# A change to a kernel

A Trainium2 kernel in raw Bass. Each change is traced through the code before it is run; then its result is given, and at the end why.

## The inputs

The reference program's inputs, by name, type and shape:

~~~text
x: float32 [2, 512, 128]
cond_1024: float32 [2, 128]
mask_BxSxSx11_ik0: int32 [2, 512, 512, 11]
L0_cond_W_self: float32 [128, 256]
L0_cond_b_self: float32 [128]
L0_cond_w_bias: float32 [11]
L0_cond_b_bias: float32 []
L0_cond_Wq: float32 [2, 128, 128]
L0_cond_bq: float32 [2, 128]
L0_cond_Wk: float32 [2, 128, 128]
L0_cond_bk: float32 [2, 128]
L0_cond_Wout: float32 [2, 16, 8, 128]
L0_cond_bout: float32 [2, 128]
L1_cond_W_ada: float32 [128, 768]
L1_cond_b_ada: float32 [768]
L1_cond_scale1: float32 [128]
L1_cond_W_qkv: float32 [128, 384]
L1_cond_b_qkv: float32 [384]
L1_cond_W_out: float32 [128, 128]
L1_cond_b_out: float32 [128]
L1_cond_scale2: float32 [128]
L1_cond_W_ff1: float32 [128, 512]
L1_cond_b_ff1: float32 [512]
L1_cond_W_ff2: float32 [512, 128]
L1_cond_b_ff2: float32 [128]
L2_cond_Wm: float32 [128, 768]
L2_cond_bm: float32 [768]
L2_cond_Lam_re: float32 [32]
L2_cond_Lam_im: float32 [32]
L2_cond_B_re: float32 [32, 128]
L2_cond_B_im: float32 [32, 128]
L2_cond_C_re: float32 [128, 32]
L2_cond_C_im: float32 [128, 32]
L2_cond_D_diag: float32 [128]
L2_cond_log_step: float32 [32]
L2_cond_Wc: float32 [128, 256]
L2_cond_bc: float32 [256]
L2_cond_W1: float32 [128, 512]
L2_cond_b1: float32 [512]
L2_cond_W2: float32 [512, 128]
L2_cond_b2: float32 [128]
L3_cond_g1: float32 [128]
L3_cond_g2: float32 [128]
L3_cond_w_qkv: float32 [128, 384]
L3_cond_b_qkv: float32 [384]
L3_cond_w_ao: float32 [128, 128]
L3_cond_b_ao: float32 [128]
L3_cond_w_fc: float32 [128, 1024]
L3_cond_b_fc: float32 [1024]
L3_cond_w_fo: float32 [512, 128]
L3_cond_b_fo: float32 [128]
L3_cond_w_t1: float32 [128, 256]
L3_cond_b_t1: float32 [256]
L3_cond_w_t2: float32 [128, 512]
L3_cond_b_t2: float32 [512]
~~~

## The kernel

This version passes the check below. Parts that the changes do not touch are left out, as marked.

~~~python
from contextlib import ExitStack
import concourse.bass as bass
from concourse import mybir
F32 = mybir.dt.float32
BF16 = mybir.dt.bfloat16
I32 = mybir.dt.int32
ALU = mybir.AluOpType
ACT = mybir.ActivationFunctionType
X_AXIS = mybir.AxisListType.X
P = 128
B, T, D = 2, 512, 128
NB = T // P
# ... lines 13 to 17 left out
RC = HC * M0
RLAST = H0 * M0 - 2 * RC
D1 = D // H1
D3 = D // H3
PAD = 32
# ... lines 23 to 28 stand in the diff
ROUND12 = 1.5 * 2.0 ** 11
TWO_PI = 6.283185307179586
TURN = (6.28125, 0.0019350051879882812, 3.0199159819e-07)
W0 = dict(ident=P, ones=P, wsv=P, wsq=P, wq=2 * P, wk=2 * P, wo=2 * P, kmask0=H0 * M0, vmask0=NC0 * P,
          bself=1, bq0=2, bk0=2, bout0=2, cond=2)
# ... lines 34 to 40 left out
def build_program(nc, w0, w1, w2, w3, rows, xt_in, adj_in, out, q_scr, k_scr):
    with ExitStack() as ctx:
        sems = {}
        def sem(name):
            if name not in sems:
                sems[name] = ctx.enter_context(nc.semaphore(name))
            return sems[name]
        def sb(name, shape, dt=F32):
            return ctx.enter_context(nc.sbuf_tensor(name, shape, dt))
        def arena(name, words):
            return [sb(name, [P, words]), 0]
        def carve(a, shape, dt=F32):
            n = 1
            for k in shape[1:]:
                n *= k
            words = n if dt in (F32, I32) else n // 2
            v = a[0][0:shape[0], a[1]:a[1] + words]
            a[1] += words
            if dt is not F32:
                v = v.bitcast(dt)
            names = "abcd"[:len(shape) - 1]
            if len(names) > 1:
                v = v.rearrange(f"p ({' '.join(names)}) -> p {' '.join(names)}",
                                **{c: k for c, k in zip(names, shape[1:])})
            return v
        packed = {}
        tiles = {}
        for tag, spec in (("w0", W0), ("w1", W1), ("w2", W2), ("w3", W3), ("rw", ROWS)):
            n = sum(spec.values())
# ... lines 70 to 76 left out
        ident, ones = W("ident"), W("ones")
        attn = arena("attn", 23 * 1024)
        early = arena("early", 4 * 1024)
        mlp = arena("mlp", 4 * B * T)
        gT = carve(mlp, [P, 4, B * T])
# ... lines 82 to 121 left out
        X = sb("X", [P, NT, P])
# ... lines 123 to 134 left out
        attn[1] = 0
        v1 = carve(attn, [P, NT, H1, PAD])
# ... lines 137 to 143 left out
        rc1 = sb("rc1", [P, 2, H1])
        attn[1] = 0
        v3 = carve(attn, [P, NIT, NB, G3, PAD])
        qa = [carve(attn, [P, G3, T], BF16) for j in range(2)]
        ka = [carve(attn, [P, G3, T], BF16) for j in range(2)]
# ... lines 149 to 165 stand in the diff
        er = carve(attn, [P, T])
        ei = carve(attn, [P, T])
        tA = carve(attn, [P, T])
        tB = carve(attn, [P, T])
        uw = carve(attn, [P, T])
# ... lines 171 to 177 left out
        attn[1] = tail
        sg3 = carve(attn, [P, 2, T])
        PP = [ctx.enter_context(nc.psum_tensor(f"pp{j}", [P, 2, 512], F32)) for j in range(4)]
        def bank(k):
            return PP[k // 2][:, k % 2, :]
        block = ctx.enter_context(nc.Block())
        pe, dve, act, pool = nc.tensor, nc.vector, nc.scalar, nc.gpsimd
        def tile_cols(i):
            return slice(i * P, (i + 1) * P)
        def half(b):
            return slice(b * T, (b + 1) * T)
        def btiles(b):
            return slice(b * NB, (b + 1) * NB)
        @block.sync
        def _(sp):
            sp.dma_start(tiles["w0"][:, :], w0).then_inc(sem("ld_w0"), 16)
# ... lines 194 to 237 stand in the diff
                  .then_inc(sem("st_out"), 16)
            sp.wait_ge(sem("st_out"), 32)
        freed = {}
        def claim(eng, k, name, value):
# ... lines 242 to 245 left out
        def _(eng):
            def mm(o, l, r, start=True, stop=True):
                return pe.matmul(o, l, r, start=start, stop=stop)
            eng.wait_ge(sem("ld_w0"), 16)
            eng.wait_ge(sem("ld_xT"), 16)
            for b in range(B):
                claim(eng, 6 + b, "keep", b + 1)
                mm(bank(6 + b)[0:1, :], ones[:, 0:1], xT[:, half(b)]).then_inc(sem("rowsum"), 1)
            claim(eng, 5, "qrow", 1)
            for b in range(B):
                last = mm(bank(5)[0:1, b * P:(b + 1) * P], W("cond")[:, b:b + 1], W("wsq"))
            last.then_inc(sem("qrow_mm"), 1)
            for b in range(B):
                claim(eng, b, "sfT", b + 1)
                mm(bank(b), W("wsv"), xT[:, half(b)], True, False)
                eng.wait_ge(sem("keep"), b + 1)
                eng.wait_ge(sem("qrow"), 1)
                mm(bank(b), qrow[:, b * P:(b + 1) * P], keep[:, half(b)], False, True).then_inc(sem("sf_mm"), 1)
            for b in range(B):
                eng.wait_ge(sem("sfT"), b + 1)
                for d in range(2):
                    n = 2 * b + d
                    claim(eng, 2 + n, "qhT", n + 1)
                    mm(bank(2 + n), W("wq")[:, tile_cols(d)], sfT[:, half(b)]).then_inc(sem("qh_mm"), 1)
            claim(eng, 6, "kblk", 4)
            for b in range(B):
                for d in range(2):
                    n = 2 * b + d
                    mm(bank(6)[:, 32 * n:32 * n + M0], W("wk")[:, tile_cols(d)], sfT[:, b * T:b * T + M0])\
                        .then_inc(sem("kh_mm"), 1)
            for b in range(B):
                eng.wait_ge(sem("kvrep"), b + 1)
                for d in range(2):
                    n = 2 * b + d
                    claim(eng, 4 + n, "vblk", n + 1)
                    for c in range(NC0):
                        last = mm(bank(4 + n)[0:RC, c * P:(c + 1) * P],
                                  kvrep[b][:, HC * c:HC * c + HC, :].rearrange("p h m -> p (h m)"),
                                  W("wo")[:, tile_cols(d)])
                    last.then_inc(sem("vf_mm"), 1)
            def l0_scores(g):
                b, d, h = g // 4, (g // 2) % 2, g % 2
                pr = PP[g % 2]
# ... lines 289 to 292 left out
                for t in range(2):
                    i = b * NB + 2 * h + t
                    last = mm(pr[:, t, 0:H0 * M0], qhT[d][:, tile_cols(i)],
                              kblk[2 * b + d][:, :, :].rearrange("p h m -> p (h m)"))
                last.then_inc(sem("s0_mm"), 1)
            def l0_turn(g):
                pr = PP[2 + g % 2]
# ... lines 300 to 302 left out
                for t in range(2):
                    for c in range(NC0):
                        n = RC if c < 2 else RLAST
                        last = pe.transpose(pr[0:n, t, c * P:(c + 1) * P],
                                            w0p[:, g % 4, t, c * RC:c * RC + n], ident)
                last.then_inc(sem("w0_tr"), 1)
            def l0_out(b):
# ... lines 310 to 312 left out
                for d in range(2):
                    eng.wait_ge(sem("vblk"), 2 * b + d + 1)
                    for c in range(NC0):
                        n = RC if c < 2 else RLAST
                        last = mm(bank(k), vblk[2 * b + d][0:n, c, :], w0T[2 * b + d][0:n, c, :],
                                  d == 0 and c == 0, d == 1 and c == NC0 - 1)
                last.then_inc(sem("o0_mm"), 1)
            def l0_back(b):
# ... lines 321 to 323 left out
                for w in range(NB):
                    last = pe.transpose(bank(k)[:, tile_cols(w)], xoT[:, tile_cols(b * NB + w)], ident)
# ... lines 326 to 341 left out
            for b in range(B):
                claim(eng, 5 + b, "gate", b + 1)
                mm(bank(5 + b)[:, 0:2 * P], bc_silu[:, b, :], W("wgate1"))
                mm(bank(5 + b)[:, 2 * P:4 * P], bc_cond[:, b, :], W("wgate2")).then_inc(sem("gate_mm"), 1)
# ... lines 346 to 359 left out
            def norm_turn(n):
                for b in range(B):
                    claim(eng, 4 + b, "hT", 2 * n + b + 1)
                    eng.wait_ge(sem("xn"), NT * n + NB * (b + 1))
                    for w in range(NB):
                        last = pe.transpose(bank(4 + b)[:, tile_cols(w)], xn[:, b * NB + w, :], ident)
                    last.then_inc(sem("norm_tr"), 1)
            def mlp_up(n, w):
                for b in range(B):
                    eng.wait_ge(sem("hT"), 2 * (3 if n else 1) + b + 1)
                    for c in range(4):
                        k = 4 * b + c
                        claim(eng, k % 4, "gT", 8 * n + k + 1)
                        mm(bank(k % 4), w[:, tile_cols(c)], hT[:, half(b)]).then_inc(sem("up_mm"), 1)
            def mlp_down(n, w):
                for b in range(B):
                    claim(eng, 6 + b, "xr", 2 * {0: 1, 1: 3, 2: 5}[n] + b + 1)
                    eng.wait_ge(sem("gT"), 8 * n + 4 * b + 4)
                    for wt in range(NB):
                        for c in range(4):
                            last = mm(bank(6 + b)[:, tile_cols(wt)], gT[:, c, tile_cols(b * NB + wt)], w(b, c),
                                      c == 0, c == 3)
                    last.then_inc(sem("down_mm"), 1)
            def qkv(n, w):
                for i in range(NT):
# ... lines 385 to 387 left out
                    mm(bank(6 + i % 2)[:, 0:3 * P], hT[:, tile_cols(i)], w).then_inc(sem("qkv_mm"), 1)
            norm_turn(0)
            qkv(0, W("wqkv1"))
            def l1_qkT(w):
                claim(eng, 6, "qkT1", w + 1)
                eng.wait_ge(sem("rope"), w // NB + 1)
                for j in range(2):
                    last = pe.transpose(bank(6)[:, tile_cols(j)], qk[:, w, j * P:(j + 1) * P], ident)
                last.then_inc(sem("qkT_mm"), 1)
            def l1_scores(w):
# ... lines 398 to 400 left out
                for j in range(2):
                    last = mm(PP[w % 2][:, j, :], qkT1[:, w % 2, 0:P],
                              kb1[:, w % 2, 4 * j:4 * j + 4, :].rearrange("p h k -> p (h k)"))
                last.then_inc(sem("s1_mm"), 1)
            def l1_turn(w):
# ... lines 406 to 408 left out
                for h in range(H1):
                    last = pe.transpose(PP[2][:, h // 4, tile_cols(h % 4)], p1[:, w % 2, h, :], ident)
                last.then_inc(sem("p1_tr"), 1)
            def l1_values(w):
# ... lines 413 to 416 left out
                for h in range(H1):
                    g = h % 4
                    last = mm(bank(6)[PAD * g:PAD * g + PAD, tile_cols(h // 4)], v1[:, w, h, :], pT1[:, w % 2, h, :])
                last.then_inc(sem("pv1_mm"), 1)
            def l1_tokens(w):
                claim(eng, 7, "otok1", w + 1)
                eng.wait_ge(sem("os1"), w + 1)
                for j in range(2):
                    last = pe.transpose(bank(7)[:, tile_cols(j)], os1[:, w % 2, j, :], ident)
# ... lines 426 to 433 left out
                if 0 <= k - 3 < NT:
                    l1_values(k - 3)
                if 0 <= k - 4 < NT:
                    l1_tokens(k - 4)
# ... lines 438 to 444 stand in the diff
                for b in range(B):
                    claim(eng, 2 + b, "xr", 2 * (4 if n else 0) + b + 1)
                    eng.wait_ge(sem("oT"), 2 * n + b + 1)
                    for wt in range(NB):
                        last = mm(bank(2 + b)[:, tile_cols(wt)], oT[:, tile_cols(b * NB + wt)], w(b))
# ... lines 450 to 458 left out
            pe.transpose(bank(0)[:, 0:P], bbar[:, :], ident).then_inc(sem("bbar_tr"), 1)
# ... lines 460 to 463 left out
            for b in range(B):
                eng.wait_ge(sem("hT"), 2 * 2 + b + 1)
                for j in range(2):
                    last = mm(bank(2 + j)[64 * b:64 * b + 64, :], bbT[:, 64 * j:64 * j + 64], hT[:, half(b)])
# ... lines 468 to 470 left out
            for b in range(B):
                claim(eng, 6 + b, "xr", 2 * 2 + b + 1)
                for wt in range(NB):
                    o = bank(6 + b)[:, tile_cols(wt)]
                    mm(o, uw[:, tile_cols(wt)], cga[:, b, :], True, False)
                    mm(o, uw2[:, tile_cols(wt)], cgb[:, b, :], False, False)
                    last = mm(o, hT[:, tile_cols(b * NB + wt)], dg[:, b, :], False, True)
# ... lines 478 to 484 left out
            for b in range(B):
                for j in range(2):
                    n = 2 * b + j
                    claim(eng, n, "res3", n + 1)
                    eng.wait_ge(sem("rope3"), b + 1)
                    for wt in range(NB):
                        last = pe.transpose(bank(n)[:, tile_cols(wt)], qk[:, b * NB + wt, j * P:(j + 1) * P], ident)
                    last.then_inc(sem("qkT3_mm"), 1)
# ... lines 493 to 568 stand in the diff
            for b in range(B):
                eng.wait_ge(sem("hT"), 2 * 5 + b + 1)
                for c in range(4):
                    k = 4 * b + c
                    claim(eng, 2 * (k % 2), "gT", 16 + k + 1)
                    claim(eng, 2 * (k % 2) + 1, "sg3", k + 1)
                    mm(bank(2 * (k % 2) + 1), W("wfc")[:, tile_cols(4 + c)], hT[:, half(b)]).then_inc(sem("fc_mm"), 1)
                    mm(bank(2 * (k % 2)), W("wfc")[:, tile_cols(c)], hT[:, half(b)]).then_inc(sem("fc_mm"), 1)
            mlp_down(2, lambda b, c: W("wfo")[:, tile_cols(c)])
        @block.scalar
        def _(eng):
            eng.dma_start(xT[:, :], xt_in).then_inc(sem("ld_xT"), 16)
            eng.dma_start(adj[0][:, :], adj_in[0]).then_inc(sem("ld_adj0"), 16)
            eng.dma_start(tiles["rw"][:, :], rows.to_broadcast([P, sum(ROWS.values())])).then_inc(sem("ld_rows"), 16)
            eng.dma_start(tiles["w1"][:, :], w1).then_inc(sem("ld_w1"), 16)
            def ident_act(o, i, bias=None, scale=None):
# ... lines 585 to 587 left out
                if scale is not None:
                    kw["scale"] = scale
# ... lines 590 to 593 left out
            act.copy(qrow[:, :], bank(5)[0:1, 0:2 * P]).then_inc(sem("qrow"), 1)
# ... lines 595 to 604 left out
            def l0_exp(g):
                eng.wait_ge(sem("sub0"), g + 1)
                act.activation(w0p[:, g % 4, :, :], w0p[:, g % 4, :, :], ACT.Exp).then_inc(sem("exp0"), 1)
            def l0_evac(g):
                b, d, h = g // 4, (g // 2) % 2, g % 2
                dst = w0T[2 * b + d]
                cols = slice(2 * h * P, 2 * h * P + 2 * P)
                pr = PP[2 + g % 2]
                eng.wait_ge(sem("w0_tr"), g + 1)
                act.copy(dst[:, 0:2, cols].rearrange("r c (t q) -> r t c q", t=2),
                         pr[0:RC, :, 0:2 * P].rearrange("r t (c q) -> r t c q", c=2)).then_inc(sem("w0T"), 1)
                act.copy(dst[0:RLAST, 2, cols].rearrange("r (t q) -> r t q", t=2),
                         pr[0:RLAST, :, 2 * P:3 * P]).then_inc(sem("w0T"), 1)
            def x0_evac(b):
                eng.wait_ge(sem("l0_back"), b + 1)
                act.copy(X[:, btiles(b), :].rearrange("p w f -> p (w f)"), bank(5 + 2 * b)).then_inc(sem("x0"), 1)
# ... lines 621 to 640 left out
            def oT_evac(n):
                for b in range(B):
                    eng.wait_ge(sem("oT_mm"), 2 * n + b + 1)
                    act.copy(oT[:, half(b)], bank(b)).then_inc(sem("oT"), 1)
            norm_evac(0)
            for k in range(NT + 3):
                w = k
                if w < NT:
# ... lines 649 to 652 left out
                    act.copy(qkT1[:, w % 2, :], bank(6)[:, 0:2 * P]).then_inc(sem("qkT1"), 1)
                w = k - 2
                if 0 <= w < NT:
# ... lines 656 to 658 left out
                    act.copy(pT1[:, w % 2, :, :].rearrange("p h q -> p (h q)"),
                             PP[2][:, :, :].rearrange("p a q -> p (a q)")).then_inc(sem("pT1"), 1)
                w = k - 3
                if 0 <= w < NT:
# ... lines 663 to 665 left out
                    act.copy(os1[:, w % 2, :, :].rearrange("p a q -> p (a q)"), bank(6)[:, 0:2 * P])\
                       .then_inc(sem("os1"), 1)
                w = k - 1
                if 0 <= w < NT:
                    eng.wait_ge(sem("sub1"), w + 1)
                    act.activation(p1[:, w % 2, :, :], p1[:, w % 2, :, :], ACT.Exp, scale=float(D1) ** -0.5)\
# ... lines 672 to 675 left out
            act.activation(col[:, 0:1], W("log_step"), ACT.Exp).then_inc(sem("dt"), 1)
            eng.wait_ge(sem("rho_in"), 1)
            act.activation(col[:, 2:3], col[:, 1:2], ACT.Exp).then_inc(sem("rho"), 1)
            eng.wait_ge(sem("turns"), 1)
            act.activation(ei[:, :], tA[:, :], ACT.Sin, scale=TWO_PI).then_inc(sem("rot"), 1)
            eng.wait_ge(sem("turns"), 2)
            act.activation(er[:, :], tB[:, :], ACT.Sin, scale=-TWO_PI, bias=W("halfpi")).then_inc(sem("rot"), 1)
            eng.wait_ge(sem("bbar_tr"), 1)
            act.copy(bbT[:, :], bank(0)[:, 0:P]).then_inc(sem("bbT"), 1)
            norm_evac(2)
            norm_evac(3)
            mlp_act(1, W("bff1_2"))
            norm_evac(4)
            for n in range(2 * B):
                eng.wait_ge(sem("qkT3_mm"), n + 1)
# ... lines 691 to 717 stand in the diff
                c = k % 4
                eng.wait_ge(sem("fc_mm"), 2 * k + 1)
                if k >= 2:
                    eng.wait_ge(sem("gT"), 16 + k - 1)
                act.activation(sg3[:, k % 2, :], bank(2 * (k % 2) + 1), ACT.Silu, bias=W("bfc")[:, 4 + c:5 + c])\
                   .then_inc(sem("sg3"), 1)
        @block.gpsimd
        def _(eng):
            def tt(o, a, b, op):
                return pool.tensor_tensor(o, a, b, op)
            pool.memset(ms3[:, 3:, :], 0.0).then_inc(sem("ms3_pad"), 1)
            pool.memset(mhalf[:, :], -0.5).then_inc(sem("mhalf"), 1)
            eng.wait_ge(sem("ld_w0"), 16)
            pool.tensor_copy(bc_cond[:, :, :], W("cond").unsqueeze(2).to_broadcast([P, B, P])).then_inc(sem("bcast"), 1)
            eng.wait_ge(sem("silu_c"), 1)
            pool.tensor_copy(bc_silu[:, :, :], silu_c[:, :].unsqueeze(2).to_broadcast([P, B, P])).then_inc(sem("bcast"), 1)
            for b in range(B):
                eng.wait_ge(sem("sfT"), b + 1)
                pool.tensor_copy(kvrep[b][:, :, :],
                                 sfT[:, b * T:b * T + M0].unsqueeze(1).to_broadcast([P, NC0 * HC, M0]))\
                    .then_inc(sem("kvrep"), 1)
            def l0_tiles(src, g):
                b, d, h = g // 4, (g // 2) % 2, g % 2
                i = b * NB + 2 * h
                return src[:, d, i * M0:(i + 2) * M0].rearrange("p (t m) -> p t m", t=2).unsqueeze(2)\
                    .to_broadcast([P, 2, H0, M0])
# ... lines 744 to 749 left out
            def l0_norm(g):
                eng.wait_ge(sem("rs0"), g + 1)
                v = w0p[:, g % 4, :, :].rearrange("p t (h m) -> p (t h) m", m=M0)
                tt(v, v, rs0[:, g % 4, :].unsqueeze(2).to_broadcast([P, 2 * H0, M0]), ALU.mult)\
# ... lines 754 to 759 left out
            pool.memset(v1[:, :, :, D1:PAD], 0.0).then_inc(sem("ones_v"), 1)
# ... lines 761 to 766 left out
            def gcols(b, j, n=None):
                g = gate[:, b, j * P:(j + 1) * P]
                return g if n is None else g.unsqueeze(1).to_broadcast([P, n, P])
# ... lines 770 to 773 left out
            def residual(n, bias):
                use = {0: 0, 1: 1, 2: 3, 3: 4, 4: 5}[n]
                for b in range(B):
# ... lines 777 to 780 left out
                    tt(Xb[:, btiles(b), :], X[:, btiles(b), :], bias(b).unsqueeze(1).to_broadcast([P, NB, P]), ALU.add)\
# ... lines 782 to 791 left out
            for w in range(NT):
# ... lines 793 to 795 left out
                tt(kb1[:, w % 2, :, :], qkT1[:, w % 2, P:2 * P].unsqueeze(1).to_broadcast([P, H1, P]),
                   W("kmask1").unsqueeze(2).to_broadcast([P, H1, P]), ALU.mult).then_inc(sem("kb1"), 1)
# ... lines 798 to 810 left out
            pool.memset(v3[:, :, :, :, D3:PAD], 0.0).then_inc(sem("ones_v"), 1)
            eng.wait_ge(sem("ones_v"), 3)
            pool.memset(v3[:, :, :, :, D3:D3 + 1], 1.0).then_inc(sem("ones_v"), 1)
            eng.wait_ge(sem("ones_v"), 4)
            for j in range(2):
                pool.memset(qa[j][64:P, :, :], 0.0).then_inc(sem("zero3"), 1)
                pool.memset(ka[j][64:P, :, :], 0.0).then_inc(sem("zero3a"), 1)
            eng.wait_ge(sem("zero3a"), 2)
            for j in range(2):
                pool.memset(ka[j][AUG:AUG + 3, :, :], 1.0).then_inc(sem("zero3"), 1)
            eng.wait_ge(sem("zero3"), 4)
            pool.tensor_copy(identb[:, :], ident).then_inc(sem("identb"), 1)
# ... lines 823 to 828 left out
            for n in range(2 * B):
                eng.wait_ge(sem("split2"), n + 1)
                tt(split[:, n, 2, :], res3[:, n, :], split[:, n, 1, :], ALU.subtract).then_inc(sem("split3"), 1)
            def values(it, par):
                if not (isinstance(it, int) and it < 2):
                    eng.wait_ge(sem("pv3_mm"), it * 2 - 2)
                pool.tensor_copy(vg[par][:, :, :, :].rearrange("p w h c -> p (w h c)"),
                                 v3[:, :, :, :, :].rearrange("p i w h c -> p (i w h c)")[:, bass.ds(it * 512, 512)])\
                    .then_inc(sem("vg"), 1)
# ... lines 838 to 847 left out
        def _(eng):
            def tt(o, a, b, op):
                return dve.tensor_tensor(o, a, b, op)
# ... lines 851 to 855 left out
            for d in range(2):
                a = adj[d][:, :].rearrange("p (n l) -> p n l", l=L)
                eng.wait_ge(sem(f"ld_adj{d}"), 16)
                dve.tensor_reduce(msum[:, d, :], a, X_AXIS, ALU.add).then_inc(sem("msum"), 1)
# ... lines 860 to 866 left out
                dve.tensor_reduce(mbias[:, d, :], adj_w[:, :, :], X_AXIS, ALU.add).then_inc(sem("mbias"), 1)
# ... lines 868 to 899 left out
            def l0_max(g):
                eng.wait_ge(sem("add0"), g + 1)
                dve.tensor_reduce(mx0[:, g % 4, :], flat(g), X_AXIS, ALU.max).then_inc(sem("mx0"), 1)
# ... lines 903 to 905 left out
            def l0_sum(g):
                eng.wait_ge(sem("exp0"), g + 1)
                dve.tensor_reduce(sm0[:, g % 4, :], flat(g), X_AXIS, ALU.add).then_inc(sem("sm0"), 1)
# ... lines 909 to 919 left out
            def modulation():
# ... lines 921 to 926 left out
                tt(modc[:, :, :], bank(4)[:, 0:24].rearrange("p (j b) -> p j b", b=B),
                   W("bmod").unsqueeze(2).to_broadcast([P, 12, B]), ALU.add).then_inc(sem("modc"), 1)
# ... lines 929 to 935 left out
                tt(modd[:, :, :], bank(7)[:, 0:8].rearrange("p (j b) -> p j b", b=B),
                   W("bmodd").unsqueeze(2).to_broadcast([P, 4, B]), ALU.add).then_inc(sem("modd"), 1)
# ... lines 938 to 965 left out
            def ssm_tables():
# ... lines 967 to 1017 left out
                for b in range(B):
# ... lines 1019 to 1021 left out
                    stt(dg[:, b, :], ident, W("dcol"), g, ALU.mult, ALU.mult).then_inc(sem("cg"), 1)
# ... lines 1023 to 1073 left out
            for b in range(B):
# ... lines 1075 to 1079 left out
                tt(r1, v, W("cos1").unsqueeze(1).to_broadcast([P, n, D1]), ALU.mult).then_inc(sem("rope_t"), 1)
                tt(r2[:, :, 0:hd], v[:, :, hd:D1], W("sin1")[:, 0:hd].unsqueeze(1).to_broadcast([P, n, hd]), ALU.mult)\
                    .then_inc(sem("rope_t"), 1)
                tt(r2[:, :, hd:D1], v[:, :, 0:hd], W("sin1")[:, hd:D1].unsqueeze(1).to_broadcast([P, n, hd]), ALU.mult)\
# ... lines 1084 to 1086 left out
            for k in range(NT + 3):
                w = k
                if w < NT:
                    eng.wait_ge(sem("s1_mm"), w + 1)
                    s = PP[w % 2][:, :, :].rearrange("p a (h k) -> p (a h) k", k=P)
                    dve.tensor_reduce(mx1[:, w % 2, :], s, X_AXIS, ALU.max).then_inc(sem("mx1"), 1)
# ... lines 1093 to 1095 left out
                    tt(p1[:, w % 2, :, :], s, mx1[:, w % 2, :].unsqueeze(2).to_broadcast([P, H1, P]), ALU.subtract)\
                        .then_inc(sem("sub1"), 1)
                w = k - 3
                if 0 <= w < NT:
                    eng.wait_ge(sem("ot1_mm"), w + 1)
                    o = bank(7)[:, 0:2 * P].rearrange("p (h c) -> p h c", c=PAD)
                    dve.reciprocal(rc1[:, w % 2, :], o[:, :, D1]).then_inc(sem("rc1"), 1)
                    eng.wait_ge(sem("rc1"), w + 1)
                    tt(otok[:, w, :].rearrange("p (h c) -> p h c", c=D1), o[:, :, 0:D1],
                       rc1[:, w % 2, :].unsqueeze(2).to_broadcast([P, H1, D1]), ALU.mult).then_inc(sem("otok1"), 1)
# ... lines 1106 to 1118 left out
            dve.tensor_tensor_scan(xs[:, :], col[:, 2:3].to_broadcast([P, T]), uw[:, :], 0.0, ALU.mult, ALU.add)\
# ... lines 1120 to 1127 left out
            for i in range(NT):
# ... lines 1129 to 1131 left out
                tt(v3[:, btiles(b), w, :, 0:D3],
                   bank(6 + i % 2)[:, 2 * P:3 * P].rearrange("p (g h c) -> p g h c", g=NG3, h=G3),
                   W("rqkv3")[:, 2 * P:3 * P].rearrange("p (g h c) -> p g h c", g=NG3, h=G3), ALU.add)\
                    .then_inc(sem("vv"), 1)
            for b in range(B):
                eng.wait_ge(sem("qk"), NT + NB * (b + 1))
                v = qk[:, btiles(b), :].rearrange("p w (r c) -> p (w r) c", c=G3)
                r1 = rt1[:, btiles(b), :].rearrange("p w (r c) -> p (w r) c", c=G3)
                r2 = rt2[:, btiles(b), :].rearrange("p w (r c) -> p (w r) c", c=G3)
                n = NB * 64
                tt(r1, v, W("cos3").unsqueeze(2).to_broadcast([P, n, G3]), ALU.mult).then_inc(sem("rope_t3"), 1)
                for e in range(2):
                    tt(r2[:, e:n:2, :], v[:, 1 - e:n:2, :],
                       W("sin3")[:, e:n:2].unsqueeze(2).to_broadcast([P, n // 2, G3]), ALU.mult)\
                        .then_inc(sem("rope_t3"), 1)
                eng.wait_ge(sem("rope_t3"), 3 * (b + 1))
                tt(v, r1, r2, ALU.add).then_inc(sem("rope3"), 1)
# ... lines 1149 to 1187 stand in the diff
                b, c = k // 4, k % 4
                eng.wait_ge(sem("fc_mm"), 2 * k + 2)
                eng.wait_ge(sem("sg3"), k + 1)
                dve.scalar_tensor_tensor(out=gT[:, c, half(b)], in0=bank(2 * (k % 2)), scalar=W("bfc")[:, c:c + 1],
                                         in1=sg3[:, k % 2, :], op0=ALU.add, op1=ALU.mult).then_inc(sem("gT"), 1)
# ... lines 1193 to 1208 left out
def _layout(inp):
# ... lines 1210 to 1220 left out
    z["ident"], z["ones"] = np.eye(P), np.ones((P, P))
# ... lines 1222 to 1264 left out
    own = (p[:, None] // 64 == np.arange(B)[None, :])
    z["sign1"] = own * np.where(q % 2 == 0, 2.0, -2.0)[:, None]
    z["sign2"] = own * -2.0
# ... lines 1268 to 1270 left out
    hd, g, c = np.meshgrid(np.arange(D3), np.arange(NG3), np.arange(G3), indexing="ij")
    perm = np.empty(P, int)
    perm[(g * 32 + hd * G3 + c).ravel()] = ((g * G3 + c) * D3 + hd).ravel()
# ... lines 1274 to 1296 left out
def kernel(**inputs):
# ... lines 1298 to 1305 left out
    q_scr = nc.dram_tensor("q_scr", (NIT, 3, 32, T), BF16, kind="Internal").ap()
    k_scr = nc.dram_tensor("k_scr", (NIT, 5, 32, T), BF16, kind="Internal").ap()
# ... lines 1308 to 1311 left out
~~~

## The check

Each version is built for the chip and then run in the instruction-level simulator with its race detector on. The run must end, and the outputs must be finite and agree with the reference within bounds. A version can fail by a data race, a semaphore race, a deadlock, NaN or inf, wrong values, a read of memory that it has not written, or a refusal by the build. The simulator fills memory that was never written with NaN and refuses most reads of bytes that still belong to an earlier tile. The race detector takes semaphore waits and drains, with what follows from them, as order. Queue order serves between TensorE's matmuls and transposes, except in the row-tile case below; on another engine it does not order a compute instruction's write after an earlier compute instruction's read, whatever the distance. It also counts as data races, when nothing orders them, two engines on one PSUM bank and 32-partition quadrant, reads included; two matmuls from different row tiles of one tiling mode into one bank and quadrant; and two Pool instructions in which different Q7 cores both read or both write the same 16 partitions, the cores being counted from each operand's start partition. A wait on an engine's compute instruction covers its earlier compute instructions. Most reads of SBUF or PSUM bytes last written under another tensor's name are refused, padding included.

## Change 1, to the kernel above

~~~diff
--- before.py
+++ after.py
@@ -23,6 +23,8 @@
 G3 = 4
 NG3 = H3 // G3
 NIT = B * NG3
+UNITS = 2 * NIT
+NROW = 9 * D3
 AUG = 96
 NEG = -9000000000000000.0
 ROUND = 1.5 * 2.0 ** 23
@@ -149,17 +151,17 @@
         split = carve(attn, [P, 2 * B, 3, T], BF16)
         res3 = carve(attn, [P, 2 * B, T])
         tail = attn[1]
-        p3 = carve(attn, [P, 2, G3, 2, T])
+        p3 = carve(attn, [P, 2, 2, NB, T])
         o3 = carve(attn, [P, NB, NIT, G3 * D3])
         mlp[1] = 0
         vg = [carve(mlp, [P, NB, G3, PAD]) for j in range(2)]
-        os3 = carve(mlp, [P, T])
-        nm3 = sb("nm3", [P, G3 * NB])
-        nr3 = sb("nr3", [P, G3 * NB])
-        ms3 = sb("ms3", [P, P // (G3 * NB), G3 * NB], BF16)
-        mT3 = sb("mT3", [3 * G3 * NB, P], BF16)
+        os3 = carve(mlp, [P, 2, T // 2])
+        nm3 = sb("nm3", [P, 2, 2 * NB])
+        nr3 = sb("nr3", [P, 2 * NB])
+        ms3 = sb("ms3", [P, P // (2 * NB), 2 * NB], BF16)
+        mT3 = sb("mT3", [3 * 2 * NB, 2, P], BF16)
         identb = sb("identb", [P, P], BF16)
-        rc3 = sb("rc3", [P, NB, G3])
+        rc3 = sb("rc3", [P, NB, 2])
         attn[1] = tail
         rt1 = carve(attn, [P, NT, 2 * P])
         rt2 = carve(attn, [P, NT, 2 * P])
@@ -194,44 +196,50 @@
             sp.dma_start(adj[1][:, :], adj_in[1]).then_inc(sem("ld_adj1"), 16)
             sp.dma_start(tiles["w2"][:, :], w2).then_inc(sem("ld_w2"), 16)
             sp.dma_start(tiles["w3"][:, :], w3).then_inc(sem("ld_w3"), 16)
-            for b in range(B):
-                sp.wait_ge(sem("split3"), 2 * b + 1)
-                for g in range(NG3):
-                    sp.dma_start(q_scr[b * NG3 + g].rearrange("i p t -> p i t"),
-                                 split[32 * g:32 * g + 32, 2 * b, :, :]).then_inc(sem("st_q"), 16)
-                sp.wait_ge(sem("split3"), 2 * b + 2)
-                for g in range(NG3):
-                    it = b * NG3 + g
-                    sp.dma_start(k_scr[it, 0:3].rearrange("i p t -> p i t"),
-                                 split[32 * g:32 * g + 32, 2 * b + 1, :, :]).then_inc(sem("st_q"), 16)
-                    sp.dma_start(k_scr[it, 3:5].rearrange("i p t -> p i t"),
-                                 split[32 * g:32 * g + 32, 2 * b + 1, 0:2, :]).then_inc(sem("st_q"), 16)
-            def load(it, par):
-                for s in range(3):
-                    qsrc = q_scr[bass.ds(it, 1)].rearrange("a i (d c) t -> (a i d) (c t)", c=G3)
-                    ksrc = k_scr[bass.ds(it, 1), s:s + 3].rearrange("a i (d c) t -> (a i d) (c t)", c=G3)
-                    r = slice(24 * s, 24 * s + 24)
-                    sp.dma_start(qa[par][r, :, :].rearrange("p c t -> p (c t)"), qsrc).then_inc(sem(f"ld_qa{par}"), 16)
-                    sp.dma_start(ka[par][r, :, :].rearrange("p c t -> p (c t)"), ksrc).then_inc(sem(f"ld_qa{par}"), 16)
-            def maxima(it, par):
-                sp.wait_ge(sem("mT3"), it + 1)
-                for i in range(3):
-                    sp.dma_start(qa[par][AUG + i:AUG + i + 1, :, :].rearrange("p c (w t) -> p (c w) t", w=NB),
-                                 mT3[16 * i:16 * i + 16, :]).then_inc(sem(f"ld_m{par}"), 16)
+            def store(n):
+                b, scr = n // 2, k_scr if n % 2 else q_scr
+                for part in range(5 if n % 2 else 3):
+                    sp.wait_ge(sem(f"split{part % 3 + 1}"), n + 1)
+                    sp.dma_start(scr[b * NG3:(b + 1) * NG3, part, :, :], split[:, n, part % 3, :])\
+                      .then_inc(sem(f"st_qk{b}"), 16)
+            def load(u, par, hp):
+                step_q = q_scr.rearrange("n i (d c) t -> (n i d) (c t)", c=G3)
+                step_k = k_scr.rearrange("n i (d c) t -> (n i d) (c t)", c=G3)
+                half_row = slice(hp * 2 * T, (hp + 1) * 2 * T)
+                heads = slice(2 * hp, 2 * hp + 2)
+                it = (u - hp) // 2 if isinstance(u, int) else u
+                qs = step_q[bass.ds(it * (3 * D3), 3 * D3), half_row]
+                ks = step_k[bass.ds(it * (5 * D3), 3 * D3), half_row]
+                row = G3 * T
+                sp.dma_start(qa[par][0:NROW, heads, :].rearrange("p c t -> p (c t)"),
+                             qs.unsqueeze(0).to_broadcast([3, 3 * D3, 2 * T])).then_inc(sem(f"ld_q{par}{hp}"), 16)
+                sp.dma_start(ka[par][0:NROW, heads, :].rearrange("p c t -> p (c t)"),
+                             bass.AP(ks.tensor, ks.offset, [[D3 * row, 3], [row, 3 * D3], [1, 2 * T]]))\
+                  .then_inc(sem(f"ld_q{par}{hp}"), 16)
+            def maxima(u, par, hp):
+                sp.wait_ge(sem("mT3"), u + 1)
+                sp.dma_start(qa[par][AUG:AUG + 3, 2 * hp:2 * hp + 2, :].rearrange("p c t -> p (c t)"), mT3[:, hp, :])\
+                  .then_inc(sem(f"ld_m{par}{hp}"), 16)
             sp.wait_ge(sem("zero3"), 4)
-            sp.wait_ge(sem("st_q"), 16 * 3 * NG3 * 1 + 16 * 3 * NG3)
-            load(0, 0)
-            maxima(0, 0)
-            load(1, 1)
+            store(0)
+            store(1)
+            sp.wait_ge(sem("st_qk0"), 16 * 8)
+            for u in range(4):
+                load(u, u // 2, u % 2)
+            store(2)
+            store(3)
+            maxima(0, 0, 0)
+            maxima(1, 0, 1)
+            def slot(u, it, par, hp):
+                sp.wait_ge(sem("st3"), u * 4 + 4)
+                load(it + 2, par, hp)
+                maxima(u + 2, 1 - par, hp)
+            sp.wait_ge(sem("st_qk1"), 16 * 8)
             with sp.Fori(0, NIT // 2 - 1) as pair:
-                it = pair * 2
-                maxima(it + 1, 1)
-                sp.wait_ge(sem("st3"), it * 16 + 16)
-                load(it + 2, 0)
-                maxima(it + 2, 0)
-                sp.wait_ge(sem("st3"), it * 16 + 32)
-                load(it + 3, 1)
-            maxima(NIT - 1, 1)
+                for j in range(4):
+                    slot(pair * 4 + j, pair * 2 + j // 2, j // 2, j % 2)
+            maxima(UNITS - 2, 1, 0)
+            maxima(UNITS - 1, 1, 1)
             for b in range(B):
                 sp.wait_ge(sem("xr"), 2 * 5 + b + 1)
                 sp.dma_start(out[:, b * T:(b + 1) * T], X[:, btiles(b), :].rearrange("p w f -> p (w f)"))\
@@ -438,7 +446,7 @@
             def out_proj(n, src, w):
                 for b in range(B):
                     claim(eng, b, "oT", 2 * n + b + 1)
-                    eng.wait_ge(sem("otok1" if n == 0 else "otok3"), NB * (b + 1))
+                    eng.wait_ge(sem("otok1" if n == 0 else "otok3"), NB * (b + 1) if n == 0 else NIT * (b + 1))
                     for wt in range(NB):
                         last = pe.transpose(bank(b)[:, tile_cols(wt)], src(b, wt), ident)
                     last.then_inc(sem("oT_mm"), 1)
@@ -493,76 +501,90 @@
             eng.wait_ge(sem("res3"), 4)
             eng.wait_ge(sem("vv"), 2 * NT)
             eng.wait_ge(sem("hT"), 2 * 4 + 2)
-            def l3_score(it, par, s):
-                h, w = s // NB, s % NB
-                eng.wait_ge(sem("max3"), it * 16 + (s - 1)) if not (isinstance(it, int) and it * 16 + s - 1 <= 0) else None
-                mm(bank(s % 2), qa[par][0:AUG, h, tile_cols(w)], ka[par][0:AUG, h, :]).then_inc(sem("s3_mm"), 1)
-            def l3_pair(it, par, s):
-                p, h = s // G3, s % G3
-                if s >= 2:
-                    eng.wait_ge(sem("exp3"), it * 8 + (s - 1))
+            def l3_score(u, par, hp, j):
+                h, w = 2 * hp + j // NB, j % NB
+                if not (isinstance(u, int) and u * 8 + j < 2):
+                    eng.wait_ge(sem("max3"), u * 8 + (j - 1))
+                mm(bank(j % 2), qa[par][0:AUG, h, tile_cols(w)], ka[par][0:AUG, h, :]).then_inc(sem("s3_mm"), 1)
+            def l3_pair(u, par, hp, s):
+                h = 2 * hp + s // 2
+                if not (isinstance(u, int) and u * 4 + s < 2):
+                    eng.wait_ge(sem("exp3"), u * 4 + (s - 1))
                 for t in range(2):
-                    last = mm(PP[1 + s % 2][:, t, :], ka[par][:, h, tile_cols(2 * p + t)], qa[par][:, h, :])
-                    if t == 0:
-                        last.then_inc(sem("st3"), 1)
+                    last = mm(PP[1 + s % 2][:, t, :], ka[par][:, h, tile_cols(2 * (s % 2) + t)], qa[par][:, h, :])
                 last.then_inc(sem("st3"), 1)
-            def l3_values(it, par, p):
-                eng.wait_ge(sem("exp3"), it * 8 + 4 * p + 4)
-                if p == 0:
-                    eng.wait_ge(sem("vg"), it + 1)
-                for t in range(2):
-                    for h in range(G3):
-                        last = mm(bank(6)[PAD * h:PAD * h + PAD, :], vg[par][:, 2 * p + t, h, :], p3[:, p, h, t, :],
-                                  p == 0 and t == 0, p == 1 and t == 1)
-                last.then_inc(sem("pv3_mm"), 1)
-            def l3_turn_max(it):
-                eng.wait_ge(sem("ms3"), it + 1)
-                if not (isinstance(it, int) and it == 0):
-                    eng.wait_ge(sem("otok3"), it)
-                pe.transpose(bank(7)[:, 0:P // 2].bitcast(BF16), ms3[:, :, :].rearrange("p i n -> p (i n)"),
+            def l3_values(u, par, hp, k):
+                if k == 0:
+                    eng.wait_ge(sem("exp3"), u * 4 + 4)
+                    eng.wait_ge(sem("vg"), (u // 2 if isinstance(u, int) else l3_it["values"]) + 1)
+                    if not (isinstance(u, int) and u == 0):
+                        eng.wait_ge(sem("os3"), u)
+                for e in range(2):
+                    for h in range(2):
+                        strip = PAD * (2 * e + h)
+                        last = mm(bank(6)[strip:strip + PAD, hp * 2 * P:(hp + 1) * 2 * P]
+                                  .rearrange("p (w q) -> p w q", w=2),
+                                  vg[par][:, k, 2 * hp + h, :],
+                                  p3[:, hp, h, k, :].rearrange("p (w e q) -> p e w q", e=2, w=2)[:, e, :, :],
+                                  k == 0, k == NB - 1)
+                if k == NB - 1:
+                    last.then_inc(sem("pv3_mm"), 1)
+            def l3_turn_max(u):
+                eng.wait_ge(sem("ms3"), u + 1)
+                if not (isinstance(u, int) and u <= 2):
+                    eng.wait_ge(sem("otok3"), u - 2)
+                pe.transpose(bank(7)[:, 2 * P:2 * P + P // 2].bitcast(BF16), ms3[:, :, :].rearrange("p i n -> p (i n)"),
                              identb[:, :]).then_inc(sem("m3_tr"), 1)
-            def l3_tokens(it):
-                eng.wait_ge(sem("os3"), it + 1)
-                for w in range(NB):
-                    last = pe.transpose(bank(7)[:, tile_cols(w)], os3[:, tile_cols(w)], ident)
+            def l3_tokens(u, hp):
+                eng.wait_ge(sem("os3"), u + 1)
+                if not (isinstance(u, int) and u >= UNITS - 3):
+                    eng.wait_ge(sem("mT3"), u + 4)
+                else:
+                    eng.wait_ge(sem("otok3"), u)
+                for w in range(2):
+                    last = pe.transpose(bank(7)[:, tile_cols(w)], os3[:, hp, tile_cols(w)], ident)
                 last.then_inc(sem("ot3_mm"), 1)
-            def l3_step(it, par, ahead):
-                eng.wait_ge(sem(f"ld_m{par}"), (it // 2 if isinstance(it, int) else it_half(it)) * 48 + 48)
+            def l3_slot(u, par, hp, ready, own=True, ahead=True, turn=True, values=True, tokens=True):
+                if own:
+                    eng.wait_ge(sem(f"ld_m{par}{hp}"), 16 * ready)
                 if ahead:
-                    eng.wait_ge(sem(f"ld_qa{1 - par}"), nxt_loads(it, par))
-                for s in range(8):
-                    l3_pair(it, par, s)
+                    eng.wait_ge(sem(f"ld_q{1 - par}{hp}"), 32 * (ready + par))
+                for s in range(4):
+                    if own:
+                        l3_pair(u, par, hp, s)
                     if ahead:
-                        l3_score(it + 1, 1 - par, 2 * s)
-                        l3_score(it + 1, 1 - par, 2 * s + 1)
-                    if s == 5:
-                        l3_values(it, par, 0)
-                l3_values(it, par, 1)
-                l3_tokens(it)
-                if ahead:
-                    eng.wait_ge(sem("mT3"), it + 1)
-                    l3_turn_max(it + 1)
-            pair_of = {}
-            def it_half(it):
-                return pair_of["now"]
-            def nxt_loads(it, par):
-                if isinstance(it, int):
-                    return ((it + 1) // 2 + 1) * 96
-                return (pair_of["now"] + (2 if par else 1)) * 96
+                        l3_score(u + 2, 1 - par, hp, 2 * s)
+                        l3_score(u + 2, 1 - par, hp, 2 * s + 1)
+                    for k in ((), (0,), (1, 2), (3,))[s] if values else ():
+                        l3_values(u - 1, par if hp else 1 - par, 1 - hp, k)
+                    if s == 0 and turn:
+                        l3_turn_max(u + 1)
+                    if s == 2 and tokens:
+                        l3_tokens(u - 2, hp)
             eng.wait_ge(sem("identb"), 1)
             eng.wait_ge(sem("ms3_pad"), 1)
-            eng.wait_ge(sem("ld_qa0"), 96)
-            for s in range(16):
-                l3_score(0, 0, s)
-            l3_turn_max(0)
+            eng.wait_ge(sem("ld_q00"), 32)
+            for j in range(8):
+                l3_score(0, 0, 0, j)
+            eng.wait_ge(sem("ld_q01"), 32)
+            for j in range(8):
+                if j == 4:
+                    l3_turn_max(0)
+                l3_score(1, 0, 1, j)
+            l3_slot(0, 0, 0, 1, values=False, tokens=False)
+            l3_slot(1, 0, 1, 1, tokens=False)
+            l3_it = {}
             with eng.Fori(0, NIT // 2 - 1) as pair:
-                pair_of["now"] = pair
-                l3_step(pair * 2, 0, True)
-                l3_step(pair * 2 + 1, 1, True)
-            l3_step(NIT - 2, 0, True)
-            l3_step(NIT - 1, 1, False)
-            eng.wait_ge(sem("max3"), 16 * NIT)
-            eng.wait_ge(sem("exp3"), 8 * NIT)
+                for j in range(4):
+                    u, par = pair * 4 + (2 + j), 1 - j // 2
+                    l3_it["values"] = pair * 2 + (1 + j) // 2
+                    l3_slot(u, par, j % 2, pair + (1 + j // 2))
+            l3_slot(UNITS - 2, 1, 0, NIT // 2, ahead=False)
+            l3_slot(UNITS - 1, 1, 1, NIT // 2, ahead=False, turn=False)
+            l3_slot(UNITS, 0, 0, 0, own=False, ahead=False, turn=False)
+            l3_tokens(UNITS - 1, 1)
+            eng.wait_ge(sem("max3"), 8 * UNITS)
+            eng.wait_ge(sem("exp3"), 4 * UNITS)
             freed.clear()
             out_proj(1, lambda b, wt: o3[:, wt, b * NG3:(b + 1) * NG3, :].rearrange("p g f -> p (g f)"), lambda b: W("wao"))
             norm_turn(5)
@@ -691,27 +713,38 @@
                 act.copy(split[:, n, 0, :], bank(n)).then_inc(sem("split1"), 1)
                 eng.wait_ge(sem("res3"), n + 1)
                 act.copy(split[:, n, 1, :], res3[:, n, :]).then_inc(sem("split2"), 1)
-            def l3_exp(it, s):
-                p, h = s // G3, s % G3
-                eng.wait_ge(sem("st3"), it * 16 + 2 * s + 2)
-                act.activation(p3[:, p, h, :, :], PP[1 + s % 2][:, :, :], ACT.Exp, scale=float(D3) ** -0.5)\
-                   .then_inc(sem("exp3"), 1)
-            def l3_mT(it):
-                eng.wait_ge(sem("m3_tr"), it + 1)
-                if not (isinstance(it, int) and it == 0):
-                    eng.wait_ge(sem("st3"), it * 16)
-                act.copy(mT3[:, :], bank(7)[0:3 * 16, 0:P // 2].bitcast(BF16)).then_inc(sem("mT3"), 1)
-            def l3_step(it, ahead):
-                for s in range(8):
-                    l3_exp(it, s)
-                eng.wait_ge(sem("pv3_mm"), it * 2 + 2)
-                act.copy(os3[:, :], bank(6)).then_inc(sem("os3"), 1)
-                if ahead:
-                    l3_mT(it + 1)
-            l3_mT(0)
-            with eng.Fori(0, NIT - 1) as it:
-                l3_step(it, True)
-            l3_step(NIT - 1, False)
+            def l3_exp(u, hp, s):
+                eng.wait_ge(sem("st3"), u * 4 + s + 1)
+                if s == 0 and not (isinstance(u, int) and u < 2):
+                    eng.wait_ge(sem("pv3_mm"), u - 1)
+                act.activation(p3[:, hp, s // 2, 2 * (s % 2):2 * (s % 2) + 2, :], PP[1 + s % 2][:, :, :], ACT.Exp,
+                               scale=float(D3) ** -0.5).then_inc(sem("exp3"), 1)
+            def l3_mT(u, hp):
+                eng.wait_ge(sem("m3_tr"), u + 1)
+                act.copy(mT3[:, hp, :], bank(7)[0:3 * 2 * NB, 2 * P:2 * P + P // 2].bitcast(BF16))\
+                    .then_inc(sem("mT3"), 1)
+            def l3_out(u, hp):
+                eng.wait_ge(sem("pv3_mm"), u + 1)
+                if not (isinstance(u, int) and u < 2):
+                    eng.wait_ge(sem("ot3_mm"), u - 1)
+                act.copy(os3[:, hp, :], bank(6)[:, hp * 2 * P:(hp + 1) * 2 * P]).then_inc(sem("os3"), 1)
+            def l3_slot(u, hp, turn=True, values=True):
+                l3_exp(u, hp, 0)
+                if turn:
+                    l3_mT(u + 1, 1 - hp)
+                for s in range(1, 4):
+                    l3_exp(u, hp, s)
+                if values:
+                    l3_out(u - 1, 1 - hp)
+            l3_mT(0, 0)
+            l3_slot(0, 0, values=False)
+            l3_slot(1, 1)
+            with eng.Fori(1, NIT - 1) as it:
+                l3_slot(it * 2, 0)
+                l3_slot(it * 2 + 1, 1)
+            l3_slot(UNITS - 2, 0)
+            l3_slot(UNITS - 1, 1, turn=False)
+            l3_out(UNITS - 1, 1)
             oT_evac(1)
             norm_evac(5)
             for k in range(8):
@@ -1149,39 +1182,50 @@
             for n in range(2 * B):
                 eng.wait_ge(sem("split1"), n + 1)
                 tt(res3[:, n, :], bank(n), split[:, n, 0, :], ALU.subtract).then_inc(sem("res3"), 1)
-            def l3_maxima(it, s):
-                h, w = s // NB, s % NB
-                eng.wait_ge(sem("s3_mm"), it * 16 + s + 1)
-                dve.tensor_reduce(nm3[:, s:s + 1], bank(s % 2), X_AXIS, ALU.max, negate=True).then_inc(sem("max3"), 1)
-            def l3_split_max(it):
-                eng.wait_ge(sem("max3"), it * 16 + 16)
-                if not (isinstance(it, int) and it == 0):
-                    eng.wait_ge(sem("m3_tr"), it)
-                dve.tensor_copy(ms3[:, 0, :], nm3[:, :]).then_inc(sem("ms3_t"), 1)
-                eng.wait_ge(sem("ms3_t"), it * 3 + 1)
-                tt(nr3[:, :], nm3[:, :], ms3[:, 0, :], ALU.subtract).then_inc(sem("ms3_t"), 1)
-                eng.wait_ge(sem("ms3_t"), it * 3 + 2)
+            def l3_maxima(u, hp, j):
+                eng.wait_ge(sem("s3_mm"), u * 8 + j + 1)
+                dve.tensor_reduce(nm3[:, hp, j:j + 1], bank(j % 2), X_AXIS, ALU.max, negate=True)\
+                    .then_inc(sem("max3"), 1)
+            def l3_split_max(u, hp):
+                eng.wait_ge(sem("max3"), u * 8 + 8)
+                if not (isinstance(u, int) and u == 0):
+                    eng.wait_ge(sem("m3_tr"), u)
+                dve.tensor_copy(ms3[:, 0, :], nm3[:, hp, :]).then_inc(sem("ms3_t"), 1)
+                eng.wait_ge(sem("ms3_t"), u * 3 + 1)
+                tt(nr3[:, :], nm3[:, hp, :], ms3[:, 0, :], ALU.subtract).then_inc(sem("ms3_t"), 1)
+                eng.wait_ge(sem("ms3_t"), u * 3 + 2)
                 dve.tensor_copy(ms3[:, 1, :], nr3[:, :]).then_inc(sem("ms3_t"), 1)
-                eng.wait_ge(sem("ms3_t"), it * 3 + 3)
+                eng.wait_ge(sem("ms3_t"), u * 3 + 3)
                 tt(ms3[:, 2, :], nr3[:, :], ms3[:, 1, :], ALU.subtract).then_inc(sem("ms3"), 1)
-            def l3_tokens(it):
-                eng.wait_ge(sem("ot3_mm"), it + 1)
-                o = bank(7).rearrange("p (w h c) -> p w h c", w=NB, h=G3)
+            def l3_tokens(u):
+                eng.wait_ge(sem("ot3_mm"), u + 1)
+                o = bank(7)[:, 0:2 * P].rearrange("p (w h c) -> p w h c", w=NB, h=2)
                 dve.reciprocal(rc3[:, :, :], o[:, :, :, D3]).then_inc(sem("rc3"), 1)
-                eng.wait_ge(sem("rc3"), it + 1)
-                tt(o3[:, :, :, :].rearrange("p w i f -> p w (i f)")[:, :, bass.ds(it * (G3 * D3), G3 * D3)]
-                   .rearrange("p w (h c) -> p w h c", h=G3),
-                   o[:, :, :, 0:D3], rc3[:, :, :].unsqueeze(3).to_broadcast([P, NB, G3, D3]), ALU.mult)\
+                eng.wait_ge(sem("rc3"), u + 1)
+                tt(o3[:, :, :, :].rearrange("p w i f -> p w (i f)")[:, :, bass.ds(u * (2 * D3), 2 * D3)]
+                   .rearrange("p w (h c) -> p w h c", h=2),
+                   o[:, :, :, 0:D3], rc3[:, :, :].unsqueeze(3).to_broadcast([P, NB, 2, D3]), ALU.mult)\
                     .then_inc(sem("otok3"), 1)
-            for s in range(16):
-                l3_maxima(0, s)
-            l3_split_max(0)
-            with eng.Fori(0, NIT - 1) as it:
-                for s in range(16):
-                    l3_maxima(it + 1, s)
-                l3_split_max(it + 1)
-                l3_tokens(it)
-            l3_tokens(NIT - 1)
+            def l3_slot(u, hp, ahead=True, tokens=True):
+                if ahead:
+                    for j in range(8):
+                        if j == 6 and tokens:
+                            l3_tokens(u - 2)
+                        l3_maxima(u + 2, hp, j)
+                    l3_split_max(u + 2, hp)
+                else:
+                    l3_tokens(u - 2)
+            for u in range(2):
+                for j in range(8):
+                    l3_maxima(u, u, j)
+                l3_split_max(u, u)
+            l3_slot(0, 0, tokens=False)
+            l3_slot(1, 1, tokens=False)
+            with eng.Fori(1, NIT - 1) as it:
+                l3_slot(it * 2, 0)
+                l3_slot(it * 2 + 1, 1)
+            for u in range(UNITS - 2, UNITS + 2):
+                l3_slot(u, u % 2, ahead=False)
             add_residual(4, ("proj_mm", 2), 2)
             norm(5, False)
             for k in range(8):
~~~

### Trace

1. Hunks in order.
 - Constants: `UNITS = 2 * NIT`, `NROW = 9 * D3`. The old `r = slice(24 * s, 24 * s + 24)` holds 3·D3 rows, so D3=8, H3=16, NG3=4, NIT=8, UNITS=16, NROW=72.
 - Buffers: `p3`, `os3`, `nm3`, `nr3`, `ms3`, `mT3`, `rc3` are reshaped for units of two heads.
 - Sync queue: `store`, `load`, `maxima`, `slot`; semaphores `st_qk0/1`, `ld_q{par}{hp}`, `ld_m{par}{hp}`.
 - `out_proj`: the `otok3` count becomes NIT·(b+1).
 - TensorE: scores on banks 0 and 1, pairs on 2 to 5, values on 6, maxima transpose and tokens on 7, ordered by `l3_slot`.
 - ScalarE: `l3_exp`, `l3_mT`, `l3_out`, `l3_slot`.
 - VectorE: `l3_maxima`, `l3_split_max`, `l3_tokens`, `l3_slot`.

2. Space. `p3` is 2·2·4·512 = 8192 words per partition, as 2·4·2·512 was. `os3` stays at 512 words and the other buffers shrink or hardly change. This closes.

3. Stores and first loads. `store(0)` issues 3 DMAs and `store(1)` issues 5, all on `st_qk0`, and `sp.wait_ge(sem("st_qk0"), 16 * 8)` asks for the full total. Each part waits for its own `split1/2/3` at n+1. `load(u, u // 2, u % 2)` for u=0..3 gives it=0,0,1,1, all in the b=0 half of the scratch. Rows: 24 q rows repeated three times; k windows start 8 rows apart within 40 rows, the old `s:s+3`. `sp.wait_ge(sem("zero3"), 4)` precedes these loads, so the zeroed rows 64 to 71 are overwritten in order. How the builder carries a register offset through `ks.offset` is not visible; nothing rests on it.

4. Does the prologue move? PE waits `ld_q00` 32 and issues unit 0's eight scores, then unit 1's, each two behind `max3`. VectorE runs maxima of unit 0, `l3_split_max(0)`, then unit 1. `l3_turn_max(0)` sits after unit 1's score j=3 and needs `ms3`≥1, which VectorE gives after `max3`=8. `m3_tr` becomes 1, ScalarE's `l3_mT(0, 0)` gives `mT3`=1, and `maxima(0, 0, 0)` gives `ld_m00`=16. It moves.

5. Slot 0 on PE: `ld_m00`≥16 and `ld_q10`≥32·(1+0)=32, both met. Pairs of unit 0, scores of unit 2, and at s=0 `l3_turn_max(1)` with `ms3`≥2; the `otok3` wait is skipped because u≤2. ScalarE runs `l3_exp(0, 0, 0)`, then `l3_mT(1, 1)`, giving `mT3`=2, then the other three exps. `maxima(1, 0, 1)` fills `ld_m01`. Score j=0 of unit 2 waits `max3`≥15, which VectorE reaches in unit 1. It moves.

6. Slot 1: `ld_m01`≥16, `ld_q11`≥32. Pairs of unit 1, scores of unit 3, `l3_turn_max(2)` with `ms3`≥3 (u≤2, so again no `otok3` wait), and values of unit 0 with `exp3`≥4. `tokens=False`, so no token transpose yet. `mT3` becomes 3 and the sync loop's first `slot` passes `st3`≥4, loads par 0 hp 0 and runs `maxima(2, 1, 0)`.

7. Could `mT3[:, hp, :]` be overwritten while `maxima(u-2)` still reads it, now that the `st3` wait in `l3_mT` is gone? ScalarE waits `m3_tr`≥u+1. PE issues that transpose in slot u-1, after slot u-2 began with a wait on unit u-2's `ld_m`. The DMA's full count therefore precedes the overwrite. Closed.

8. Slot 2, first trip of PE's `Fori`: pair=0, j=0, u=2, par=1, hp=0, ready=1. Waits: `ld_m10`≥16 from `maxima(2)`, and `ld_q00`≥32·(1+1)=64 from the loop's load. Both are met. At s=0: pair 0 of unit 2, scores 0 and 1 of unit 4, then `if s == 0 and turn: l3_turn_max(u + 1)`.
 The argument is an expression, so the `isinstance` exemption is off, and even as a number 3 it exceeds 2. `eng.wait_ge(sem("otok3"), u - 2)` asks for 3-2 = 1.

9. Who can supply `otok3`=1? The printed producer is VectorE's `l3_tokens`, whose first line is `eng.wait_ge(sem("ot3_mm"), u + 1)`, so for unit 0 `ot3_mm`≥1. The only printed increment of `ot3_mm` is in PE's `l3_tokens`. Slots 0 and 1 pass `tokens=False`; the first call is `if s == 2 and tokens: l3_tokens(u - 2, hp)` in slot 2, two trips of the s loop behind the blocked wait. PE's queue runs its instruction stream in order at a semaphore wait; the Trainium skill's TensorE page grants reordering only of LDWEIGHTS ahead of in-flight MATMULs, which cannot carry the token transpose over this wait.
 Could another increment of `otok3` exist? The old `out_proj` expected NB·(b+1), hence 8 in all, one for each of the 8 iterations, and the new one expects 16 for 16 units. Both totals agree with `l3_tokens` as the sole producer.

10. Test the opposite reading, that the constant is right and the order was misread. `l3_tokens(0)` waits `mT3`≥u+4=4, meaning `l3_mT(3)` must have finished, and that needs `m3_tr`≥4 from `l3_turn_max(3)`. So tokens 0 is placed after turn 3 by its own wait as well, while turn 3 waits for tokens 0 to be drained. The two waits form a cycle regardless of place in the slot. In general turn v asks for tokens up to v-3 drained, and tokens v-3 asks for `mT3`≥v+1, which turn v must feed.

11. The other engines at that point. VectorE takes maxima j=0,1 of unit 4, then waits `s3_mm`≥35, since PE has issued only 34 scores; its `l3_tokens(0)` lies at j=6. ScalarE does `l3_exp(2, 0, 0)` and waits `m3_tr`≥4. Sync waits `mT3`≥4 in `maxima(3)` once `st3`≥8 lets it through. All four are held by PE.

12. Remaining places before the stall. Bank 7 has turns at columns 256 to 319 only, each PE write preceded by `ms3`: is ScalarE's read of turn v-1 over before turn v is written? Turn 1 in slot 0 follows `ld_m00`, which follows `mT3`≥1; turn 2 in slot 1 follows `ld_m01`, hence `mT3`≥2. Closed.
 Bank 6: values of unit 0 are written in slot 1 after `vv`≥16 and read by `l3_out` only after `pv3_mm`≥1. Banks 2 to 5 are rewritten behind `exp3`. The values' four output strips are column tiles with full 128-row contraction, so no row tiles meet. No earlier race shows.

13. Weighing: the `otok3` wait in `l3_turn_max(3)` and the `ot3_mm`/`mT3` chain of `l3_tokens(0)` wait on each other on every schedule, in the first trip of the loop. No printed race or refusal comes before it. The forecast is a deadlock.

Verdict before the run: it deadlocks (chance of passing: 3 in 100).

### Result

The version deadlocked.

~~~text
DeadlockException: Deadlock detected!
simulate(): machine quiescent with 13 timeline(s) still parked — deadlock:
  Core 0: PE waits for DVE, DVE waits for PE.
  The program has branches, so an instruction said to be still to come may never run.
  Core 0: PE is stuck at I-1197 (Matmult, kernel.py:536): otok3 (Sem202) is 0 and must be >= 1. DVE I-3129 (TensorTensor, kernel.py:883) would add 1, but comes 10 instructions after I-3111, where DVE is stuck; 5 more instructions would add to it.
  Core 0: DVE is stuck at I-3111 (TensorReduce, kernel.py:1187): s3_mm (Sem195) is 34 and must be >= 35. PE I-1190 (Matmult, kernel.py:256) adds 1 on each pass of its loop, and PE is stuck in that loop at I-1197; 31 more instructions would add to it.
  Core 0: SP is stuck at I-157 (DMACopy, kernel.py:221): mT3 (Sem114) is 3 and must be >= 4. ACT I-2020 (TensorCopy, kernel.py:724) would add 1, but ACT is stuck at it; 2 more instructions would add to it.
  Core 0: ACT is stuck at I-2020 (TensorCopy, kernel
~~~

## Trying a fix

Steps 8 to 10 found this: PE's `otok3` 0 against 1 is `l3_turn_max(3)`, and DVE's `s3_mm` 34 against 35 follows from it. The wait must name only tokens already issued: turn u follows tokens u-4, hence count u-3. The message is cut at ACT.

~~~diff
--- before.py
+++ after.py
@@ -533,5 +533,5 @@
                 eng.wait_ge(sem("ms3"), u + 1)
                 if not (isinstance(u, int) and u <= 2):
-                    eng.wait_ge(sem("otok3"), u - 2)
+                    eng.wait_ge(sem("otok3"), u - 3)
                 pe.transpose(bank(7)[:, 2 * P:2 * P + P // 2].bitcast(BF16), ms3[:, :, :].rearrange("p i n -> p (i n)"),
                              identb[:, :]).then_inc(sem("m3_tr"), 1)
~~~

Turn 3 now asks for 0 and turn 4 for 1, after tokens 0 in slot 2. Bank 7 still alternates: turn u follows the drain of tokens u-4, and tokens u-3 follow `mT3` at u+1. The tail waits on `otok3` directly. Counts for `ld_m`, `ld_q`, `pv3_mm` and `os3` close through unit 15. The remaining risk is a hidden race or wrong values in the loop trips the stall kept from running. Chance of passing: 85 in 100.

The patched version passed the check.

The pass confirms that the slip was one count in `l3_turn_max` and that the check finds no second fault behind it; the patched version was not run on a chip. The patch cures the fault and gives up nothing. The new wait adds no order: `ms3` at u+1 comes from `l3_split_max(u)`, which stands after VectorE's tokens u-4, so the wait at u-3 was already implied. The exemption `u <= 2` can stay.

## Why change 1 failed

The rule comes from the code: a wait whose count cannot be reached without an instruction behind it on the same queue never ends. Before the change PE called `l3_tokens(it)` ahead of `l3_turn_max(it + 1)`, so the `otok3` wait named tokens already issued.

A chip would hang too (not run): PE stands at a semaphore that nothing can raise, and the Trainium skill names unsatisfiable waits as a cause of hangs.

The trace in hindsight. The forecast of a deadlock was right. Step 8 decided it by computing 3-2 = 1 in the first loop trip; steps 9 and 10 closed the cycle through `tokens=False` and `mT3`≥4.

In step 11, "All four are held by PE" does not match the step's list, which names three other queues, VectorE, ScalarE and sync. Sync waits for ScalarE, as the message says, and so is held by PE only through it.

The register offset through `ks.offset`, left open in step 3, gave no fault in the patched version. Step 2's "shrink or hardly change" passes over `mT3`, which doubles from 256 to 512 bytes per partition; the patched version keeps that size, so space was not at fault.

To carry over. When a change to a software pipeline adds or changes a wait for a drained unit, write the wait's unit index beside the slot in which the waiting queue issues what that unit's drain needs. Then check whether a wait already present, here `ms3`, covers the reads in question.
